# A change to a kernel

A Trainium2 kernel in raw Bass. Each change is traced through the code before it is run; then its result is given, and at the end why.

## The inputs

From the reference program:

~~~python
kernel_name = 'mk_flamingo_gated_d1_seqx_r4_b91f9f'
~~~

The reference program's inputs, by name, type and shape:

~~~text
x: float32 [4, 512, 512]
ctx_2048: float32 [4, 512, 512]
mask_Bx1xS2_ff0: float32 [4, 1, 512]
g_xattn: float32 [1]
g_ffn: float32 [1]
L0_ffn_U: float32 [8, 512, 64]
L0_ffn_V: float32 [8, 64, 512]
L0_ffn_W1: float32 [512, 512]
L0_ffn_b1: float32 [512]
L0_ffn_W2: float32 [512, 8]
L0_ffn_b2: float32 [8]
~~~

## The kernel

This version passes the check below. Lines that stand in the diff are not repeated here, as marked.

~~~python
from contextlib import ExitStack
import concourse.bass as bass
# ... lines 3 to 13 stand in the diff
AMAX_LEAST = 1e-12
# ... lines 15 to 21 stand in the diff
def gated_block(nc, x_in, ctx_in, mask_in, g_xattn, g_ffn, U_in, V_in, W1_in, b1_in, W2_in, b2_in, out):
    B, S, D = x_in.shape
    K, _, R = U_in.shape
    KR = K * R
    T = S // P
    C = D // P
    E = KR // P
    assert T == C == E == 4 and D == KR == 512 and ctx_in.shape[1] == D
    W = T * D
    HW = W // 2
    with ExitStack() as stack:
        def sb(name, shape, dt=F32):
            return stack.enter_context(nc.sbuf_tensor(name, shape, dt))
        def sem(name):
            return stack.enter_context(nc.semaphore(name))
        x = sb("x", [P, B * T, D])
        xn = sb("xn", [P, B, W])
        cx = sb("cx", [P, B, W])
# ... lines 40 to 59 stand in the diff
        b2 = sb("b2", [P, K])
        gates = sb("gates", [P, 2])
# ... lines 62 to 67 stand in the diff
        ve = sb("ve", [P, B + 1, T])
        root = sb("root", [P, B + 1, T])
# ... lines 70 to 85 stand in the diff
        top = sb("top", [P, T])
        low = sb("low", [P, T, K])
        ex = sb("ex", [P, T, K])
        tot = sb("tot", [P, T])
        rtot = sb("rtot", [P, T])
        alpha = sb("alpha", [P, T, K])
# ... lines 92 to 98 stand in the diff
            return turn[(T + t) % 3][:, :].rearrange("p (c s) -> p c s", s=P)
        def turn_y(t):
            return turn[(2 * T + t) % 3][:, :].rearrange("p (c s) -> p c s", s=P)
        x_loaded = [sem(f"x_loaded{b}") for b in range(B)]
# ... lines 103 to 117 stand in the diff
        root_ready = sem("root_ready")
# ... lines 119 to 129 stand in the diff
        xqT_ready = sem("xqT_ready")
        attn_ready = sem("attn_ready")
        x1_ready = sem("x1_ready")
        y_ready = sem("y_ready")
        y_turned = sem("y_turned")
        y_hi_ready = sem("y_hi_ready")
        y_lo_ready = sem("y_lo_ready")
        h_ready = sem("h_ready")
        relu_ready = sem("relu_ready")
        logits_ready = sem("logits_ready")
        low_ready = sem("low_ready")
        ex_ready = sem("ex_ready")
        vy_ready = sem("vy_ready")
        z_ready = sem("z_ready")
        z_turned = sem("z_turned")
        z_hi_ready = sem("z_hi_ready")
        z_lo_ready = sem("z_lo_ready")
        o_ready = sem("o_ready")
        result_ready = sem("result_ready")
        dve_done = sem("dve_done")
        block = stack.enter_context(nc.Block())
        @block.sync
        def _(sp):
            def load_x(b):
                sp.dma_start(x[:, b * T:(b + 1) * T, :],
                             x_in[b].rearrange("(t p) d -> p t d", p=P)).then_inc(x_loaded[b], 16)
# ... lines 156 to 173 stand in the diff
                    sp.dma_start(out[b, t * P:(t + 1) * P, :], x[:, b * T + t, :]).then_inc(out_stored, 16)
            sp.wait_ge(out_stored, 16 * B * T)
        @block.gpsimd
# ... lines 177 to 182 stand in the diff
                nc.gpsimd.affine_select(out=m[:, :], in_=m[:, :], compare_op=ALU.not_equal, fill=1.0, base=0,
                                        pattern=[[-1, P]], channel_multiplier=1).then_inc(consts_ready, 1)
            pool.wait_ge(consts_ready, 2)
            def inverse_root(n, slot):
# ... lines 187 to 216 stand in the diff
                inverse_root(B + b, B)
        @block.scalar
        def _(act):
            act.dma_start(gates[:, 0:1], g_xattn.unsqueeze(0).to_broadcast([P, 1])).then_inc(small_loaded, 16)
            act.dma_start(gates[:, 1:2], g_ffn.unsqueeze(0).to_broadcast([P, 1])).then_inc(small_loaded, 16)
            act.dma_start(b2[:, :], b2_in.unsqueeze(0).to_broadcast([P, K])).then_inc(small_loaded, 16)
# ... lines 223 to 231 stand in the diff
                for t in range(T):
# ... lines 233 to 263 stand in the diff
                act.wait_ge(ln_ready, B + b + 1)
                for t in range(T):
                    nc.scalar.activation(y[:, t, :], x[:, b * T + t, :], ACT.Identity,
                                         bias=nmr[:, B, t:t + 1], scale=rstd[:, B, t:t + 1]).then_inc(y_ready, 1)
            def hi_y(b):
                for t in range(T):
# ... lines 270 to 277 stand in the diff
            def exp_low(b):
                act.wait_ge(low_ready, b + 1)
                nc.scalar.activation(ex[:, :, :], low[:, :, :], ACT.Exp).then_inc(ex_ready, 1)
            def hi_z(b):
                for t in range(T):
# ... lines 283 to 307 stand in the diff
            done = [0]
            def link(ins):
                done[0] += 1
# ... lines 311 to 320 stand in the diff
                moments_end(slot)
            def moments_end(slot):
                for t in range(T):
                    join(T - 1)
                    link(v.bn_aggr(mv[:, slot, t, :], bn[:, t, :]))
                join()
                v.tensor_scalar(ve[:, slot, :], mv[:, slot, :, 1], LN_EPS, None, ALU.add).then_inc(var_ready, 1)
            def norms(n, slot):
                dve.wait_ge(root_ready, n + 1)
                dve.wait_ge(var_ready, n + 1)
                link(v.tensor_tensor(newt[:, :], root[:, slot, :], root[:, slot, :], ALU.mult))
                join()
                link(v.tensor_tensor(newt[:, :], newt[:, :], ve[:, slot, :], ALU.mult))
                join()
                link(v.tensor_scalar(newt[:, :], newt[:, :], -0.5, 1.5, ALU.mult, ALU.add))
                join()
                link(v.tensor_tensor(rstd[:, slot, :], root[:, slot, :], newt[:, :], ALU.mult))
                join()
                v.scalar_tensor_tensor(nmr[:, slot, :], mv[:, slot, :, 0], -1.0, rstd[:, slot, :],
                                       ALU.mult, ALU.mult).then_inc(ln_ready, 1)
            def x_max(b):
                dve.wait_ge(xn_ready, b + 1)
                link(v.tensor_reduce(amax[:, 0, b:b + 1], xn[:, b, :], AX.X, ALU.max, apply_absolute_value=True))
# ... lines 344 to 366 stand in the diff
                     .then_inc(ready, 1)
            xq2 = xq[:, :, :].rearrange("p t d -> p (t d)")
# ... lines 369 to 382 stand in the diff
                dve.wait_ge(x1_ready, T * b + t + 1)
                link(v.bn_stats(bn[:, t, :], xt))
            def lo_y(b, t):
                dve.wait_ge(y_hi_ready, T * b + t + 1)
                here = slice(t * P, (t + 1) * P)
                v.tensor_tensor(yT_lo[:, :, here], turn_y(t), yT_hi[:, :, here], ALU.subtract)\
                 .then_inc(y_lo_ready, 1)
            def softmax_down(b):
                dve.wait_ge(logits_ready, b + 1)
                lg = logits[:, 0:T * K].rearrange("p (t k) -> p t k", k=K)
                link(v.tensor_tensor(logit[:, :, :], lg, b2[:, :].unsqueeze(1).to_broadcast([P, T, K]), ALU.add))
                join()
                link(v.tensor_reduce(top[:, :], logit[:, :, :], AX.X, ALU.max))
                join()
                v.tensor_tensor(low[:, :, :], logit[:, :, :], top[:, :].unsqueeze(2).to_broadcast([P, T, K]),
                                ALU.subtract).then_inc(low_ready, 1)
            def softmax_up(b):
                dve.wait_ge(ex_ready, b + 1)
                link(v.tensor_reduce(tot[:, :], ex[:, :, :], AX.X, ALU.add))
                join()
                link(v.reciprocal(rtot[:, :], tot[:, :]))
                join()
                link(v.tensor_tensor(alpha[:, :, :], ex[:, :, :], rtot[:, :].unsqueeze(2).to_broadcast([P, T, K]),
                                     ALU.mult))
                join()
            def weigh(b, t):
                dve.wait_ge(vy_ready, T * b + t + 1)
                if t == 0:
                    dve.wait_ge(z_turned, T * b)
                v.scalar_tensor_tensor(z[:, t, :].rearrange("p (k r) -> p k r", r=R),
                                       prod[t][:, :].rearrange("p (k r) -> p k r", r=R), Z_DOWN,
                                       alpha[:, t, :].unsqueeze(2).to_broadcast([P, K, R]),
                                       ALU.mult, ALU.mult).then_inc(z_ready, 1)
            def lo_z(b, t):
                dve.wait_ge(z_hi_ready, T * b + t + 1)
                here = slice(t * P, (t + 1) * P)
                v.tensor_tensor(zT_lo[:, :, here], turn_z(t), zT_hi[:, :, here], ALU.subtract)\
                 .then_inc(z_lo_ready, 1)
            def add_ffn(b, t):
                dve.wait_ge(o_ready, T * b + t + 1)
# ... lines 423 to 442 stand in the diff
            link(v.reciprocal(wup[:, :], wpow[:, :]))
# ... lines 444 to 484 stand in the diff
                    quantise_x(b + 1)
                softmax_down(b)
                if ahead:
                    quantise_ctx(b + 1, (0,))
                softmax_up(b)
# ... lines 490 to 515 stand in the diff
            mm, transpose = nc.tensor.matmul, nc.tensor.transpose
            def turn_tile(dst, src, eye):
# ... lines 518 to 543 stand in the diff
                    elif b:
                        pe.wait_ge(y_lo_ready, T * (b - 1) + t + 2)
                    turn_tile(turn_x(t), xq[:, t, :], ident16[:, :]).then_inc(xq_turned, 1)
            def attend(b, t):
                if t == 0:
                    pe.wait_ge(cq_ready, 2 * b + 2)
                if b:
                    pe.wait_ge(z_ready, T * (b - 1) + t + 1)
                pe.wait_ge(xqT_ready, T * b + t + 1)
                for c in range(C):
                    last = mm(prod[t][:, :], xqT[:, c, t * P:(t + 1) * P], cq[:, c, :],
                              start=(c == 0), stop=(c == C - 1))
                last.then_inc(attn_ready, 1)
            def turn_y1(b, t):
                pe.wait_ge(y_ready, T * b + t + 1)
                if t == 3:
                    pe.wait_ge(y_lo_ready, T * b + 1)
                elif b:
                    pe.wait_ge(z_lo_ready, T * (b - 1) + t + 2)
                turn_tile(turn_y(t), y[:, t, :], ident[:, :]).then_inc(y_turned, 1)
            def hidden(b):
                pe.wait_ge(y_lo_ready, T * b + T)
                for e in range(C):
                    if b:
                        pe.wait_ge(result_ready, T * (b - 1) + e + 1)
# ... lines 569 to 588 stand in the diff
                    pe.wait_ge(z_lo_ready, T * b + 1)
                elif ahead:
                    pe.wait_ge(xqT_ready, T * (b + 1) + t + 2)
                turn_tile(turn_z(t), z[:, t, :], ident[:, :]).then_inc(z_turned, 1)
            def o_products(b, t, ahead):
                pe.wait_ge(z_lo_ready, T * b + t + 1)
                if ahead:
                    pe.wait_ge(x1_ready, T * (b + 1) + t + 1)
# ... lines 597 to 634 stand in the diff
_INS = ["x", "ctx_2048", "mask_Bx1xS2_ff0", "g_xattn", "g_ffn", "L0_ffn_U", "L0_ffn_V", "L0_ffn_W1", "L0_ffn_b1",
        "L0_ffn_W2", "L0_ffn_b2"]
def kernel(**inputs):
    import numpy as np
    import concourse.bacc as bacc
    from concourse.bass_utils import run_bass_kernel_spmd
    nc = bacc.Bacc("TRN2", target_bir_lowering=False, num_devices=1)
    arrays, args = {}, []
    for name in _INS:
        a = np.ascontiguousarray(inputs[name])
        arrays[f"in_{name}"] = a
        args.append(nc.dram_tensor(f"in_{name}", a.shape, mybir.dt.from_np(a.dtype), kind="ExternalInput").ap())
    out = nc.dram_tensor("out", arrays["in_x"].shape, F32, kind="ExternalOutput").ap()
    gated_block(nc, *args, out)
    result = run_bass_kernel_spmd(nc, [arrays], core_ids=[0])
    return result.results[0]["out"]
~~~

## The check

Each version is built for the chip and then run in the instruction-level simulator with its race detector on. The run must end, and the outputs must be finite and agree with the reference within bounds. A version can fail by a data race, a semaphore race, a deadlock, NaN or inf, wrong values, a read of memory that it has not written, or a refusal by the build. The simulator fills memory that was never written with NaN and refuses most reads of bytes that still belong to an earlier tile. The race detector takes semaphore waits and drains, with what follows from them, as order. Queue order serves between TensorE's matmuls and transposes, except in the row-tile case below; on another engine it does not order a compute instruction's write after an earlier compute instruction's read, whatever the distance. It also counts as data races, when nothing orders them, two engines on one PSUM bank and 32-partition quadrant, reads included; two matmuls from different row tiles of one tiling mode into one bank and quadrant; and two Pool instructions in which different Q7 cores both read or both write the same 16 partitions, the cores being counted from each operand's start partition. A wait on an engine's compute instruction covers its earlier compute instructions. Most reads of SBUF or PSUM bytes last written under another tensor's name are refused, padding included.

## Change 1, to the kernel above

~~~diff
--- before.py
+++ after.py
@@ -3,11 +3,12 @@
 from concourse import mybir
 F32 = mybir.dt.float32
 F16 = mybir.dt.float16
+BF16 = mybir.dt.bfloat16
+U16 = mybir.dt.uint16
 U32 = mybir.dt.uint32
 ALU = mybir.AluOpType
 ACT = mybir.ActivationFunctionType
 AX = mybir.AxisListType
-ABSMAX = bass.bass_isa.ReduceOp.absmax
 P = 128
 FP8_MAX = 448.0
 FP8_LEAST = 2.0 ** -6
@@ -15,7 +16,8 @@
 LN_EPS = 1e-5
 KEEP4 = 2.0 ** 20
 EXPONENT = 0x7F800000
-HALF = 0x00400000
+EXPONENT16 = 0x7F80
+HALF16 = 0x0040
 WEIGHT_TOP = 2.0 ** 14
 WEIGHT_LEAST = 2.0 ** -100
 Z_DOWN = 2.0 ** -9
@@ -40,20 +42,22 @@
         xq = sb("xq", [P, T, D], F16)
         cq = sb("cq", [P, C, D], F16)
         xqT = sb("xqT", [P, C, S], F16)
-        magic = sb("magic", [P, 2, HW])
+        magic = sb("magic", [P, 2, W], BF16)
         shifted = sb("shifted", [P, 2, HW])
         y = sb("y", [P, T, D])
         yT_hi = sb("yT_hi", [P, C, S], F16)
         yT_lo = sb("yT_lo", [P, C, S], F16)
         hT = sb("hT", [P, C, S])
         z = sb("z", [P, T, KR])
-        zT_hi = sb("zT_hi", [P, E, S], F16)
-        zT_lo = sb("zT_lo", [P, E, S], F16)
+        zT = sb("zT", [P, 2, E, S], F16)
+        zT_hi, zT_lo = zT[:, 0], zT[:, 1]
         W1_hi, W1_lo = sb("W1_hi", [P, C, D], F16), sb("W1_lo", [P, C, D], F16)
         VT_hi, VT_lo = sb("VT_hi", [P, C, KR], F16), sb("VT_lo", [P, C, KR], F16)
         UT_hi, UT_lo = sb("UT_hi", [P, E, D], F16), sb("UT_lo", [P, E, D], F16)
-        W1_raw, V_raw, U_raw = hT, z, y
-        U_raw4 = U_raw[:, :, :].rearrange("p c (k r) -> p c k r", r=R)
+        W1_raw, V_raw, VT32 = hT[:, :, :], z[:, :, :], z[:, :, :]
+        U_raw = zT[:, :, :, :].rearrange("p a e s -> p (a e s)").bitcast(F32).rearrange("p (c q) -> p c q", q=KR)
+        U_raw4 = U_raw.rearrange("p c (k r) -> p c k r", r=R)
+        UT32 = xn[:, 0, :].rearrange("p (e d) -> p e d", d=D)
         tmask = sb("tmask", [P, B, D])
         W2 = sb("W2", [P, C, K])
         b1 = sb("b1", [P, C])
@@ -62,6 +66,7 @@
         tgates = sb("tgates", [P, 2])
         ident = sb("ident", [P, P])
         ident16 = sb("ident16", [P, P], F16)
+        ones = sb("ones", [3, P])
         minus_half = sb("minus_half", [P, T])
         bn = sb("bn", [P, T, 6])
         mv = sb("mv", [P, B + 1, T, 2])
@@ -70,16 +75,20 @@
         newt = sb("newt", [P, T])
         rstd = sb("rstd", [P, B + 1, T])
         nmr = sb("nmr", [P, B + 1, T])
-        wmax = sb("wmax", [P, 3])
-        wall = sb("wall", [P, 3])
+        wsum = sb("wsum", [P, 3])
+        wtop = sb("wtop", [3, 1])
+        wdiag = sb("wdiag", [3, 3])
         wpow = sb("wpow", [P, 3])
         wup = sb("wup", [P, 3])
         wdown = sb("wdown", [P, 3])
         amax = sb("amax", [P, 2, B])
         amax2 = sb("amax2", [P, 2])
+        atop = sb("atop", [2, 1])
+        adiag = sb("adiag", [2, 2])
         aall = sb("aall", [P, 2])
         qrec = sb("qrec", [P, 2])
         qscale = sb("qscale", [P, 2])
+        qscale20 = sb("qscale20", [P, 2])
         undo_a = sb("undo_a", [P, 1])
         undo_o = sb("undo_o", [P, 1])
         logit = sb("logit", [P, T, K])
@@ -92,7 +101,7 @@
         prod = [stack.enter_context(nc.psum_tensor(f"prod{t}", [P, 512], F32)) for t in range(4)]
         turn = [stack.enter_context(nc.psum_tensor(f"turn{n}", [P, 512], F32)) for n in range(3)]
         logits = stack.enter_context(nc.psum_tensor("logits", [P, 512], F32))
-        banks8 = [*prod, *turn, logits]
+        top_turned, top_all = logits[:, 0:P], logits[:, P:2 * P]
         def turn_x(t):
             return turn[t % 3][:, :].bitcast(F16)[:, 0:D].rearrange("p (c s) -> p c s", s=P)
         def turn_z(t):
@@ -103,15 +112,20 @@
         ctx_loaded = [sem(f"ctx_loaded{b}") for b in range(B)]
         w_loaded = [sem(f"w_loaded{n}") for n in range(3)]
         small_loaded = sem("small_loaded")
+        mask_loaded = sem("mask_loaded")
         out_stored = sem("out_stored")
         consts_ready = sem("consts_ready")
         ones_laid = sem("ones_laid")
         gates_ready = sem("gates_ready")
-        wmax_ready = sem("wmax_ready")
+        w_summed = sem("w_summed")
+        wtop_turned = sem("wtop_turned")
+        wdiag_ready = sem("wdiag_ready")
         wall_ready = sem("wall_ready")
         wscale_ready = sem("wscale_ready")
-        w_turned = sem("w_turned")
-        w_scaled = sem("w_scaled")
+        v_turned = sem("v_turned")
+        v_out = sem("v_out")
+        u_turned = sem("u_turned")
+        u_out = sem("u_out")
         w_hi_ready = sem("w_hi_ready")
         w_lo_ready = sem("w_lo_ready")
         var_ready = sem("var_ready")
@@ -119,11 +133,14 @@
         ln_ready = sem("ln_ready")
         xn_ready = sem("xn_ready")
         amax_ready = sem("amax_ready")
+        atop_turned = sem("atop_turned")
+        adiag_ready = sem("adiag_ready")
         aall_ready = sem("aall_ready")
         mask_added = sem("mask_added")
         tmask_ready = sem("tmask_ready")
         qscale_ready = sem("qscale_ready")
-        scaled_ready = sem("scaled_ready")
+        x_scaled = sem("x_scaled")
+        ctx_scaled = sem("ctx_scaled")
         xq_ready = sem("xq_ready")
         cq_ready = sem("cq_ready")
         xq_turned = sem("xq_turned")
@@ -156,18 +173,17 @@
             def load_ctx(b):
                 sp.dma_start(cx[:, b, :].rearrange("p (c n) -> p c n", n=D),
                              ctx_in[b].rearrange("(c p) n -> p c n", p=P)).then_inc(ctx_loaded[b], 16)
-            sp.dma_start(W1_raw[:, :, :], W1_in.rearrange("(c p) e -> p c e", p=P)).then_inc(w_loaded[0], 16)
-            load_x(0)
-            sp.dma_start(V_raw[:, :, :], V_in.rearrange("k r d -> (k r) d").rearrange("(e p) d -> p e d", p=P))\
+            for b in range(B):
+                load_x(b)
+                load_ctx(b)
+            sp.dma_start(W1_raw, W1_in.rearrange("(c p) e -> p c e", p=P)).then_inc(w_loaded[0], 16)
+            sp.dma_start(V_raw, V_in.rearrange("k r d -> (k r) d").rearrange("(e p) d -> p e d", p=P))\
               .then_inc(w_loaded[1], 16)
-            load_x(1)
+            sp.dma_start(tmask[:, :, :].rearrange("p b d -> p (b d)"),
+                         mask_in.rearrange("b o d -> o (b d)").to_broadcast([P, B * D])).then_inc(mask_loaded, 16)
             for c in range(C):
                 sp.dma_start(U_raw4[:, c], U_in[:, c * P:(c + 1) * P, :].rearrange("k p r -> p k r"))\
                   .then_inc(w_loaded[2], 16)
-            for b in range(2, B):
-                load_x(b)
-            for b in range(B):
-                load_ctx(b)
             for b in range(B):
                 for t in range(T):
                     sp.wait_ge(result_ready, T * b + t + 1)
@@ -177,6 +193,7 @@
         def _(pool):
             for m in (ident, ident16):
                 nc.gpsimd.memset(m[:, :], 0.0).then_inc(ones_laid, 1)
+            nc.gpsimd.memset(ones[:, :], 1.0)
             nc.gpsimd.memset(minus_half[:, :], -0.5)
             pool.wait_ge(ones_laid, 2)
             for m in (ident, ident16):
@@ -187,30 +204,19 @@
                 pool.wait_ge(var_ready, n + 1)
                 nc.gpsimd.tensor_tensor(root[:, slot, :], ve[:, slot, :], minus_half[:, :], ALU.pow)\
                   .then_inc(root_ready, 1)
-            def lo_part(n, lo, scaled, hi):
-                pool.wait_ge(w_hi_ready, n + 1)
-                nc.gpsimd.tensor_tensor(lo, scaled, hi, ALU.subtract).then_inc(w_lo_ready, 1)
             def add_mask(b):
                 pool.wait_ge(xn_ready, b + 1)
-                xb = x[:, b * T:(b + 1) * T, :]
-                nc.gpsimd.tensor_tensor(xb, xb, tmask[:, b:b + 1, :].to_broadcast([P, T, D]), ALU.add)\
-                  .then_inc(mask_added, 1)
-            inverse_root(0, 0)
-            inverse_root(1, 1)
-            pool.wait_ge(wmax_ready, 3)
-            nc.gpsimd.partition_all_reduce(wall[:, :], wmax[:, :], P, ABSMAX).then_inc(wall_ready, 1)
-            inverse_root(2, 2)
+                for t in range(T):
+                    xt = x[:, b * T + t, :]
+                    nc.gpsimd.tensor_tensor(xt, xt, tmask[:, b, :], ALU.add).then_inc(mask_added, 1)
+            for b in range(B):
+                inverse_root(b, b)
             pool.wait_ge(gates_ready, 1)
+            pool.wait_ge(mask_loaded, 16)
             nc.gpsimd.tensor_scalar(tmask[:, :, :], tmask[:, :, :], tgates[:, 0:1], 1.0, ALU.mult, ALU.mult)\
               .then_inc(tmask_ready, 1)
-            inverse_root(3, 3)
-            lo_part(0, W1_lo[:, :, :], W1_raw[:, :, :], W1_hi[:, :, :])
             pool.wait_ge(tmask_ready, 1)
             add_mask(0)
-            pool.wait_ge(amax_ready, 1)
-            nc.gpsimd.partition_all_reduce(aall[:, :], amax2[:, :], P, ABSMAX).then_inc(aall_ready, 1)
-            lo_part(1, VT_lo[:, :, :], V_raw[:, :, :], VT_hi[:, :, :])
-            lo_part(2, UT_lo[:, :, :], U_raw[:, :, :], UT_hi[:, :, :])
             inverse_root(B, B)
             for b in range(1, B):
                 add_mask(b)
@@ -223,9 +229,7 @@
             act.dma_start(b1[:, :], b1_in.rearrange("(c p) -> p c", p=P),
                           allow_slow_non_contiguous=True).then_inc(small_loaded, 16)
             act.dma_start(W2[:, :, :], W2_in.rearrange("(c p) k -> p c k", p=P)).then_inc(small_loaded, 16)
-            act.dma_start(tmask[:, :, :].rearrange("p b d -> p (b d)"),
-                          mask_in.rearrange("b o d -> o (b d)").to_broadcast([P, B * D])).then_inc(small_loaded, 16)
-            act.wait_ge(small_loaded, 6 * 16)
+            act.wait_ge(small_loaded, 5 * 16)
             nc.scalar.activation(tgates[:, :], gates[:, :], ACT.Tanh).then_inc(gates_ready, 1)
             def norm_x(b):
                 act.wait_ge(ln_ready, b + 1)
@@ -233,31 +237,22 @@
                     last = nc.scalar.activation(xn[:, b, t * D:(t + 1) * D], x[:, b * T + t, :], ACT.Identity,
                                                 bias=nmr[:, b, t:t + 1], scale=rstd[:, b, t:t + 1])
                 last.then_inc(xn_ready, 1)
-            def parts_of_turned(n, raw, hi):
-                act.wait_ge(w_turned, 4 * n)
-                for c in range(4):
-                    bank = banks8[4 * (n - 1) + c]
-                    nc.scalar.activation(raw[:, c, :], bank[:, :], ACT.Copy, scale=wup[:, n:n + 1])
-                    last = nc.scalar.activation(hi[:, c, :], bank[:, :], ACT.Copy, scale=wup[:, n:n + 1])
-                last.then_inc(w_hi_ready, 1)
-            norm_x(0)
-            norm_x(1)
-            act.wait_ge(wscale_ready, 1)
-            nc.scalar.activation(W1_raw[:, :, :], W1_raw[:, :, :], ACT.Copy, scale=wup[:, 0:1]).then_inc(w_scaled, 1)
-            act.wait_ge(w_scaled, 1)
-            nc.scalar.activation(W1_hi[:, :, :], W1_raw[:, :, :], ACT.Copy).then_inc(w_hi_ready, 1)
-            norm_x(2)
-            parts_of_turned(1, V_raw, VT_hi)
-            norm_x(3)
-            parts_of_turned(2, U_raw, UT_hi)
-            def scale_halves(b):
-                for which, src in ((0, xn), (1, cx)):
-                    for h in range(2):
-                        half = src[:, b, h * HW:(h + 1) * HW]
-                        nc.scalar.activation(half, half, ACT.Copy, scale=qscale[:, which:which + 1])\
-                          .then_inc(scaled_ready, 1)
-            def turn_out_x(b):
-                for t in range(T):
+            def sum_abs(n, raw, junk):
+                nc.scalar.activation(junk.bitcast(BF16), raw, ACT.Abs, accum_out=wsum[:, n:n + 1])\
+                  .then_inc(w_summed, 1)
+            def hi_part(n, hi, raw):
+                act.wait_ge(w_summed, n + 1)
+                nc.scalar.activation(hi[:, :, :], raw, ACT.Copy, scale=wup[:, n:n + 1]).then_inc(w_hi_ready, 1)
+            def scale_half(b, which, h):
+                if b:
+                    act.wait_ge((xq_ready, cq_ready)[which], 2 * b)
+                src = (xn, cx)[which][:, b, h * HW:(h + 1) * HW]
+                nc.scalar.activation(magic[:, which, h * HW:(h + 1) * HW], src, ACT.Copy,
+                                     scale=qscale20[:, which:which + 1])
+                nc.scalar.activation(src, src, ACT.Copy, scale=qscale[:, which:which + 1])\
+                  .then_inc((x_scaled, ctx_scaled)[which], 1)
+            def turn_out_x(b, tiles=range(T)):
+                for t in tiles:
                     act.wait_ge(xq_turned, T * b + t + 1)
                     nc.scalar.activation(xqT[:, :, t * P:(t + 1) * P], turn_x(t), ACT.Copy).then_inc(xqT_ready, 1)
             def norm_x1(b):
@@ -270,8 +265,8 @@
                     act.wait_ge(y_turned, T * b + t + 1)
                     nc.scalar.activation(yT_hi[:, :, t * P:(t + 1) * P], turn_y(t), ACT.Copy)\
                       .then_inc(y_hi_ready, 1)
-            def relu_h(b):
-                for c in range(C):
+            def relu_h(b, chunks):
+                for c in chunks:
                     act.wait_ge(h_ready, C * b + c + 1)
                     nc.scalar.activation(hT[:, c, :], prod[c][:, :], ACT.Relu,
                                          bias=b1[:, c:c + 1], scale=wdown[:, 0:1]).then_inc(relu_ready, 1)
@@ -283,25 +278,54 @@
                     act.wait_ge(z_turned, T * b + t + 1)
                     nc.scalar.activation(zT_hi[:, :, t * P:(t + 1) * P], turn_z(t), ACT.Copy)\
                       .then_inc(z_hi_ready, 1)
+            act.wait_ge(w_loaded[0], 16)
+            sum_abs(0, W1_raw, W1_hi[:, :, :])
+            for c in range(C):
+                act.wait_ge(v_turned, C)
+                last = nc.scalar.activation(VT32[:, c, :], prod[c][:, :], ACT.Copy)
+            last.then_inc(v_out, 1)
             act.wait_ge(qscale_ready, 1)
-            scale_halves(0)
-            turn_out_x(0)
-            scale_halves(1)
-            act.wait_ge(w_lo_ready, 3)
+            for which in (1, 0):
+                for h in range(2):
+                    scale_half(0, which, h)
+            act.wait_ge(v_out, 1)
+            sum_abs(1, VT32, VT_hi[:, :, :])
+            turn_out_x(0, (0, 1))
+            act.wait_ge(w_loaded[2], 16 * C)
+            sum_abs(2, U_raw, UT_hi[:, :, :])
+            turn_out_x(0, (2, 3))
+            act.wait_ge(wscale_ready, 1)
+            hi_part(0, W1_hi, W1_raw)
+            act.wait_ge(xq_ready, 2)
+            for e in range(E):
+                act.wait_ge(u_turned, e + 1)
+                nc.scalar.activation(UT32[:, e, :], prod[e][:, :], ACT.Copy).then_inc(u_out, 1)
             norm_x1(0)
             hi_y(0)
+            hi_part(1, VT_hi, VT32)
+            act.wait_ge(u_out, E)
+            hi_part(2, UT_hi, UT32)
+            act.wait_ge(w_lo_ready, 1)
             for b in range(B):
                 ahead = b + 1 < B
-                relu_h(b)
+                if ahead:
+                    scale_half(b + 1, 0, 0)
+                    scale_half(b + 1, 0, 1)
+                relu_h(b, (0, 1))
+                if ahead:
+                    scale_half(b + 1, 1, 0)
+                relu_h(b, (2, 3))
                 if ahead:
                     turn_out_x(b + 1)
                 exp_low(b)
+                if ahead:
+                    scale_half(b + 1, 1, 1)
+                if b == 0:
+                    act.wait_ge(w_lo_ready, 3)
                 hi_z(b)
                 if ahead:
                     norm_x1(b + 1)
                     hi_y(b + 1)
-                if b + 2 < B:
-                    scale_halves(b + 2)
         @block.vector
         def _(dve):
             v = nc.vector
@@ -311,10 +335,15 @@
                 ins.then_inc(dve_done, 1)
             def join(but=0):
                 dve.wait_ge(dve_done, done[0] - but)
-            def weight_max(n, raw):
-                dve.wait_ge(w_loaded[n], 16 * (1 if n < 2 else C))
-                v.tensor_reduce(wmax[:, n:n + 1], raw[:, :, :], AX.XY, ALU.max, apply_absolute_value=True)\
-                 .then_inc(wmax_ready, 1)
+            def lo_part(n, lo, raw, hi):
+                dve.wait_ge(w_hi_ready, n + 1)
+                v.scalar_tensor_tensor(lo[:, :, :], raw, wup[:, n:n + 1], hi[:, :, :], ALU.mult, ALU.subtract)\
+                 .then_inc(w_lo_ready, 1)
+            def over_partitions(n, top, diag, turned, ready):
+                dve.wait_ge(turned, 1)
+                link(v.tensor_reduce(top[:, :], top_turned[0:n, :], AX.X, ALU.max))
+                join()
+                v.tensor_scalar(diag[:, :], ident[0:n, 0:n], top[:, :], None, ALU.mult).then_inc(ready, 1)
             def moments(b, slot):
                 for t in range(T):
                     link(v.bn_stats(bn[:, t, :], x[:, b * T + t, :]))
@@ -344,23 +373,23 @@
             def ctx_max(b):
                 dve.wait_ge(ctx_loaded[b], 16)
                 link(v.tensor_reduce(amax[:, 1, b:b + 1], cx[:, b, :], AX.X, ALU.max, apply_absolute_value=True))
-            def quantise(dst, src, count, halves, ready):
+            def quantise(dst, src, which, halves, scaled, count, ready):
                 k = len(halves)
                 part = [slice(h * HW, (h + 1) * HW) for h in halves]
-                m = [magic[:, h, :] for h in halves]
+                m = [magic[:, which, p] for p in part]
                 for i in range(k):
-                    dve.wait_ge(scaled_ready, count + halves[i] + 1)
-                    link(v.tensor_scalar(m[i].bitcast(U32), src[:, part[i]].bitcast(U32), EXPONENT, HALF,
+                    dve.wait_ge(scaled, count + halves[i] + 1)
+                    link(v.tensor_scalar(m[i].bitcast(U16), m[i].bitcast(U16), EXPONENT16, HALF16,
                                          ALU.bitwise_and, ALU.bitwise_or))
+                least = 1.5 * FP8_LEAST * KEEP4
                 for i in range(k):
                     join(k - 1)
-                    link(v.tensor_scalar(m[i], m[i], 1.5 * FP8_LEAST, KEEP4, ALU.max, ALU.mult))
+                    link(v.scalar_tensor_tensor(shifted[:, halves[i], :], m[i], least, src[:, part[i]],
+                                                ALU.max, ALU.add))
                 for i in range(k):
                     join(k - 1)
-                    link(v.tensor_tensor(shifted[:, halves[i], :], src[:, part[i]], m[i], ALU.add))
-                for i in range(k):
-                    join(k - 1)
-                    link(v.tensor_tensor(dst[:, part[i]], shifted[:, halves[i], :], m[i], ALU.subtract))
+                    link(v.scalar_tensor_tensor(dst[:, part[i]], m[i], least, shifted[:, halves[i], :],
+                                                ALU.max, ALU.subtract))
                 for i in range(k):
                     join(k - 1 - i)
                     v.tensor_scalar(dst[:, part[i]], dst[:, part[i]], FP8_MAX, -FP8_MAX, ALU.min, ALU.max)\
@@ -369,14 +398,13 @@
             cq2 = cq[:, :, :].rearrange("p c n -> p (c n)")
             def quantise_x(b, halves=(0, 1)):
                 dve.wait_ge(xq_turned, T * b)
-                quantise(xq2, xn[:, b, :], 4 * b, halves, xq_ready)
+                quantise(xq2, xn[:, b, :], 0, halves, x_scaled, 2 * b, xq_ready)
             def quantise_ctx(b, halves=(0, 1)):
                 dve.wait_ge(attn_ready, T * b)
-                quantise(cq2, cx[:, b, :], 4 * b + 2, halves, cq_ready)
+                quantise(cq2, cx[:, b, :], 1, halves, ctx_scaled, 2 * b, cq_ready)
             def add_attn(b, t):
                 dve.wait_ge(attn_ready, T * b + t + 1)
-                if t == 0:
-                    dve.wait_ge(mask_added, b + 1)
+                dve.wait_ge(mask_added, T * b + t + 1)
                 xt = x[:, b * T + t, :]
                 v.scalar_tensor_tensor(xt, prod[t][:, :], undo_a[:, :], xt, ALU.mult, ALU.add)\
                  .then_inc(x1_ready, 1)
@@ -423,20 +451,42 @@
                 xt = x[:, b * T + t, :]
                 v.scalar_tensor_tensor(xt, prod[t][:, :], undo_o[:, :], xt, ALU.mult, ALU.add)\
                  .then_inc(result_ready, 1)
-            weight_max(0, W1_raw)
             dve.wait_ge(x_loaded[0], 16)
             moments(0, 0)
-            weight_max(1, V_raw)
-            dve.wait_ge(x_loaded[1], 16)
-            moments(1, 1)
+            ctx_max(0)
             norms(0, 0)
-            weight_max(2, U_raw)
-            norms(1, 1)
-            dve.wait_ge(x_loaded[2], 16)
-            moments(2, 2)
-            x_max(0)
+            for b in range(1, B):
+                dve.wait_ge(x_loaded[b], 16)
+                moments(b, b)
+                ctx_max(b)
+                norms(b, b)
+                x_max(b - 1)
+            x_max(B - 1)
+            join()
+            v.tensor_reduce(amax2[:, :], amax[:, :, :], AX.X, ALU.max).then_inc(amax_ready, 1)
+            dve.wait_ge(consts_ready, 2)
+            over_partitions(2, atop, adiag, atop_turned, adiag_ready)
+            dve.wait_ge(aall_ready, 1)
+            link(v.tensor_scalar(aall[:, :], top_all[:, 0:2], AMAX_LEAST, None, ALU.max))
+            join()
+            link(v.reciprocal(qrec[:, :], aall[:, :]))
+            join()
+            v.tensor_scalar(qscale20[:, :], qrec[:, :], -FP8_MAX, KEEP4, ALU.mult, ALU.mult).then_inc(qscale_ready, 1)
+            v.tensor_scalar(qscale[:, :], qrec[:, :], -FP8_MAX, None, ALU.mult).then_inc(qscale_ready, 1)
+            link(v.tensor_scalar(aall[:, :], aall[:, :], 1.0 / FP8_MAX, None, ALU.mult))
+            dve.wait_ge(gates_ready, 1)
+            join()
+            link(v.tensor_tensor(undo_a[:, :], aall[:, 0:1], aall[:, 1:2], ALU.mult))
+            join()
+            link(v.tensor_tensor(undo_a[:, :], undo_a[:, :], tgates[:, 0:1], ALU.mult))
+            quantise_ctx(0)
+            quantise_x(0, (0,))
+            quantise_x(0, (1,))
+            add_attn(0, 0)
+            over_partitions(3, wtop, wdiag, wtop_turned, wdiag_ready)
+            add_attn(0, 1)
             dve.wait_ge(wall_ready, 1)
-            link(v.tensor_scalar(wpow[:, :], wall[:, :], WEIGHT_LEAST, None, ALU.max))
+            link(v.tensor_scalar(wpow[:, :], top_all[:, 0:3], WEIGHT_LEAST, None, ALU.max))
             join()
             link(v.tensor_scalar(wpow[:, :].bitcast(U32), wpow[:, :].bitcast(U32), EXPONENT, None, ALU.bitwise_and))
             join()
@@ -444,41 +494,19 @@
             link(v.tensor_scalar(wdown[:, :], wpow[:, :], 1.0 / WEIGHT_TOP, None, ALU.mult))
             join()
             v.tensor_scalar(wup[:, :], wup[:, :], WEIGHT_TOP, None, ALU.mult).then_inc(wscale_ready, 1)
-            norms(2, 2)
-            dve.wait_ge(x_loaded[3], 16)
-            moments(3, 3)
-            x_max(1)
-            norms(3, 3)
-            x_max(2)
-            ctx_max(0)
-            x_max(3)
-            for b in range(1, B):
-                ctx_max(b)
-            join()
-            v.tensor_reduce(amax2[:, :], amax[:, :, :], AX.X, ALU.max).then_inc(amax_ready, 1)
-            dve.wait_ge(aall_ready, 1)
-            link(v.tensor_scalar(aall[:, :], aall[:, :], AMAX_LEAST, None, ALU.max))
-            join()
-            link(v.reciprocal(qrec[:, :], aall[:, :]))
-            join()
-            v.tensor_scalar(qscale[:, :], qrec[:, :], FP8_MAX, None, ALU.mult).then_inc(qscale_ready, 1)
-            quantise_x(0)
-            quantise_ctx(0)
-            dve.wait_ge(gates_ready, 1)
-            link(v.tensor_scalar(aall[:, :], aall[:, :], 1.0 / FP8_MAX, None, ALU.mult))
-            join()
-            link(v.tensor_tensor(undo_a[:, :], aall[:, 0:1], aall[:, 1:2], ALU.mult))
+            add_attn(0, 2)
+            add_attn(0, 3)
+            moments_end(B)
             link(v.scalar_tensor_tensor(undo_o[:, :], wdown[:, 1:2], 1.0 / Z_DOWN, wdown[:, 2:3], ALU.mult, ALU.mult))
             join()
-            link(v.tensor_tensor(undo_a[:, :], undo_a[:, :], tgates[:, 0:1], ALU.mult))
             link(v.tensor_tensor(undo_o[:, :], undo_o[:, :], tgates[:, 1:2], ALU.mult))
-            join()
-            for t in range(T):
-                add_attn(0, t)
-            moments_end(B)
+            dve.wait_ge(wscale_ready, 1)
+            lo_part(0, W1_lo, W1_raw, W1_hi)
             norms(B, B)
             for t in range(T):
                 lo_y(0, t)
+            lo_part(1, VT_lo, VT32, VT_hi)
+            lo_part(2, UT_lo, UT32, UT_hi)
             for b in range(B):
                 ahead = b + 1 < B
                 if ahead:
@@ -490,26 +518,28 @@
                 weigh(b, 0)
                 if ahead:
                     quantise_ctx(b + 1, (1,))
-                for t in range(1, T):
-                    weigh(b, t)
-                    lo_z(b, t - 1)
+                weigh(b, 1)
+                lo_z(b, 0)
+                weigh(b, 2)
+                lo_z(b, 1)
                 if ahead:
                     add_attn(b + 1, 0)
-                lo_z(b, T - 1)
-                if ahead:
-                    for t in range(1, T):
-                        add_attn(b + 1, t)
+                weigh(b, 3)
+                lo_z(b, 2)
+                if ahead:
+                    add_attn(b + 1, 1)
+                    add_attn(b + 1, 2)
+                lo_z(b, 3)
+                if ahead:
+                    add_attn(b + 1, 3)
                     moments_end(B)
                     norms(B + b + 1, B)
                 add_ffn(b, 0)
                 add_ffn(b, 1)
-                if ahead:
-                    lo_y(b + 1, 0)
-                    lo_y(b + 1, 1)
                 add_ffn(b, 2)
                 if ahead:
-                    lo_y(b + 1, 2)
-                    lo_y(b + 1, 3)
+                    for t in range(T):
+                        lo_y(b + 1, t)
                 add_ffn(b, 3)
         @block.tensor
         def _(pe):
@@ -518,26 +548,31 @@
                 for c in range(4):
                     last = transpose(dst[:, c, :], src[:, c * P:(c + 1) * P], eye)
                 return last
-            def three_pass(dst, a_hi, a_lo, m_hi, m_lo):
+            def three_pass(dst, a_hi, a_lo, m_hi, m_lo, between=()):
+                between = iter(between)
                 for c in range(4):
                     mm(dst, a_hi(c), m_hi(c), start=(c == 0), stop=False)
+                    next(between, None)
                     mm(dst, a_hi(c), m_lo(c), start=False, stop=False)
-                for c in range(4):
+                    next(between, None)
+                    next(between, None)
                     last = mm(dst, a_lo(c), m_hi(c), start=False, stop=(c == 3))
+                    next(between, None)
                 return last
+            def spread(src, n, top, diag, turned, wanted, ready):
+                transpose(top_turned[0:n, :], src, ident[:, :]).then_inc(turned, 1)
+                pe.wait_ge(wanted, 1)
+                mm(top_all[:, 0:n], ones[0:n, :], diag[:, :], start=True, stop=True).then_inc(ready, 1)
             pe.wait_ge(consts_ready, 2)
             pe.wait_ge(w_loaded[1], 16)
             for c in range(C):
                 for e in range(E):
-                    last = transpose(banks8[c][:, e * P:(e + 1) * P], V_raw[:, e, c * P:(c + 1) * P], ident[:, :])
-                last.then_inc(w_turned, 1)
-            pe.wait_ge(w_loaded[2], 16 * C)
-            for e in range(E):
-                for c in range(C):
-                    last = transpose(banks8[4 + e][:, c * P:(c + 1) * P], U_raw[:, c, e * P:(e + 1) * P], ident[:, :])
-                last.then_inc(w_turned, 1)
-            def turn_xq(b):
-                for t in range(T):
+                    last = transpose(prod[c][:, e * P:(e + 1) * P], V_raw[:, e, c * P:(c + 1) * P], ident[:, :])
+                last.then_inc(v_turned, 1)
+            pe.wait_ge(amax_ready, 1)
+            spread(amax2[:, :], 2, atop, adiag, atop_turned, adiag_ready, aall_ready)
+            def turn_xq(b, tiles=range(T)):
+                for t in tiles:
                     pe.wait_ge(xq_ready, 2 * b + t // 2 + 1)
                     if t == 3:
                         pe.wait_ge(xqT_ready, T * b + 1)
@@ -569,20 +604,18 @@
                     cols = slice(e * P, (e + 1) * P)
                     three_pass(prod[e][:, :], lambda c: W1_hi[:, c, cols], lambda c: W1_lo[:, c, cols],
                                lambda c: yT_hi[:, c, :], lambda c: yT_lo[:, c, :]).then_inc(h_ready, 1)
+            def v_products(b, t, between=()):
+                rows = slice(t * P, (t + 1) * P)
+                three_pass(prod[t][:, :], lambda c: yT_hi[:, c, rows], lambda c: yT_lo[:, c, rows],
+                           lambda c: VT_hi[:, c, :], lambda c: VT_lo[:, c, :], between).then_inc(vy_ready, 1)
             def logit_products(b):
-                if b:
-                    pe.wait_ge(low_ready, b)
                 for t in range(T):
                     for c in range(C):
-                        if t == 0:
-                            pe.wait_ge(relu_ready, C * b + c + 1)
                         last = mm(logits[:, t * K:(t + 1) * K], hT[:, c, t * P:(t + 1) * P], W2[:, c, :],
                                   start=(c == 0), stop=(c == C - 1))
-                last.then_inc(logits_ready, 1)
-            def v_products(b, t):
-                rows = slice(t * P, (t + 1) * P)
-                three_pass(prod[t][:, :], lambda c: yT_hi[:, c, rows], lambda c: yT_lo[:, c, rows],
-                           lambda c: VT_hi[:, c, :], lambda c: VT_lo[:, c, :]).then_inc(vy_ready, 1)
+                        if (t, c) == (T - 1, C - 1):
+                            last.then_inc(logits_ready, 1)
+                        yield
             def turn_z1(b, t, ahead):
                 pe.wait_ge(z_ready, T * b + t + 1)
                 if t == 3:
@@ -597,38 +630,58 @@
                 rows = slice(t * P, (t + 1) * P)
                 three_pass(prod[t][:, :], lambda c: zT_hi[:, c, rows], lambda c: zT_lo[:, c, rows],
                            lambda c: UT_hi[:, c, :], lambda c: UT_lo[:, c, :]).then_inc(o_ready, 1)
-            pe.wait_ge(w_hi_ready, 3)
-            turn_xq(0)
-            for t in range(T):
-                attend(0, t)
+            pe.wait_ge(v_out, 1)
+            turn_xq(0, (0, 1))
+            attend(0, 0)
+            attend(0, 1)
+            pe.wait_ge(w_summed, 3)
+            pe.wait_ge(aall_ready, 1)
+            pe.wait_ge(qscale_ready, 1)
+            spread(wsum[:, :], 3, wtop, wdiag, wtop_turned, wdiag_ready, wall_ready)
+            turn_xq(0, (2, 3))
+            attend(0, 2)
+            attend(0, 3)
+            for e in range(E):
+                pe.wait_ge(x1_ready, e + 1)
+                for c in range(C):
+                    last = transpose(prod[e][:, c * P:(c + 1) * P], U_raw[:, c, e * P:(e + 1) * P], ident[:, :])
+                last.then_inc(u_turned, 1)
             for t in range(T):
                 turn_y1(0, t)
-            pe.wait_ge(w_lo_ready, 3)
+            pe.wait_ge(w_lo_ready, 1)
+            pe.wait_ge(u_out, E)
             hidden(0)
             for b in range(B):
                 ahead = b + 1 < B
                 if ahead:
                     turn_xq(b + 1)
-                logit_products(b)
-                v_products(b, 0)
-                for t in range(1, T):
-                    v_products(b, t)
-                    turn_z1(b, t - 1, ahead)
+                if b:
+                    pe.wait_ge(low_ready, b)
+                else:
+                    pe.wait_ge(w_lo_ready, 2)
+                pe.wait_ge(relu_ready, C * (b + 1))
+                v_products(b, 0, logit_products(b))
+                v_products(b, 1)
+                turn_z1(b, 0, ahead)
+                v_products(b, 2)
+                turn_z1(b, 1, ahead)
                 if ahead:
                     attend(b + 1, 0)
-                turn_z1(b, T - 1, ahead)
-                if ahead:
-                    for t in range(1, T):
-                        attend(b + 1, t)
-                o_products(b, 0, ahead)
-                o_products(b, 1, ahead)
-                if ahead:
-                    turn_y1(b + 1, 0)
-                    turn_y1(b + 1, 1)
-                o_products(b, 2, ahead)
-                if ahead:
-                    turn_y1(b + 1, 2)
-                    turn_y1(b + 1, 3)
+                v_products(b, 3)
+                turn_z1(b, 2, ahead)
+                if ahead:
+                    attend(b + 1, 1)
+                    attend(b + 1, 2)
+                turn_z1(b, 3, ahead)
+                if ahead:
+                    attend(b + 1, 3)
+                if not b:
+                    pe.wait_ge(w_lo_ready, 3)
+                for t in range(3):
+                    o_products(b, t, ahead)
+                if ahead:
+                    for t in range(T):
+                        turn_y1(b + 1, t)
                 o_products(b, 3, ahead)
                 if ahead:
                     hidden(b + 1)
~~~

### Trace

1. The diff, in order.
- Constants: BF16, U16, EXPONENT16 and HALF16 replace HALF and ABSMAX.
- Buffers: `magic` becomes `[P, 2, W]` BF16. `zT` holds hi and lo halves and also U_raw. VT32 is `z` and UT32 is `xn[:, 0]`. New small tiles are `ones`, `wsum`, `wtop`, `wdiag`, `atop`, `adiag` and `qscale20`. `top_turned` and `top_all` are columns of the `logits` bank.
- Semaphores: w_summed, wtop_turned, wdiag_ready, v_turned, v_out, u_turned, u_out, atop_turned, adiag_ready, mask_loaded, x_scaled and ctx_scaled are new; scaled_ready, w_scaled and others go.
- SP: load order changes, and the mask load moves to SP.
- Pool: the all-reduces and lo parts go; `ones` is set; the mask is added per tile.
- ACT: `sum_abs`, `hi_part` and `scale_half` are new, and the order is rearranged.
- DVE: `lo_part`, `over_partitions` and a new `quantise` are added, and the prologue and steady loop are reordered.
- PE: V is turned into `prod`, `spread` is added, U is turned later, logits are interleaved with `v_products`, and the steady loop is reordered.

2. Space. `magic` was 2*1024*4 = 8192 bytes per partition and is now 2*2048*2 = 8192. `zT` is 2*4*512*2 = 8192, equal to the two old tiles. `U_raw` needs 4*512*4 = 8192 and fills it exactly. `ones` adds 512 bytes and the rest is tens of bytes, so growth is small.

3. Who writes `ones` before `spread` reads it? Pool's `memset(ones)` precedes the affine_selects that raise `consts_ready`, and PE runs `pe.wait_ge(consts_ready, 2)`. That wait covers Pool's earlier instructions. Closed.

4. The logits bank in the first spread. PE transposes amax2 to `logits[0:2, 0:128]` and raises atop_turned. DVE reduces after that wait, joins, writes `adiag` and raises adiag_ready. PE waits for it, then writes `top_all[:, 0:2]`. DVE reads after aall_ready. The second spread waits `qscale_ready, 1`, which the `qscale20` instruction raises; that comes after the read of `top_all` and two joins. The bank is handed over properly.

5. Operands of that matmul: K=2 with stationary `[2, 128]` and moving `[2, 2]`, giving `[128, 2]` fp32 in one bank. The sum over k of a diagonal gives each partition both maxima. The value is right, and PSUM receives fp32.

6. The scales. DVE issues:
`v.tensor_scalar(qscale20[:, :], ...).then_inc(qscale_ready, 1)`
`v.tensor_scalar(qscale[:, :], ...).then_inc(qscale_ready, 1)`
So qscale_ready is 1 once `qscale20` is written and 2 only once `qscale` is written. ACT runs `act.wait_ge(qscale_ready, 1)` and then `scale_half(0, 1, 0)`. Its first activation reads `qscale20[:, 1:2]`, covered at value 1. Its second reads `scale=qscale[:, which:which + 1]`. Does anything else hold that read until value 2?

7. For b = 0 the guard `if b:` skips the only wait inside `scale_half`. Between the wait for 1 and the second activation there is only the first activation. The earlier ACT waits (`v_turned`, `w_loaded[0]`) do not come from DVE after the qscale instruction. A wait covers an engine's earlier instructions, and `qscale` is the later one. Hence the write of `qscale` and ACT's read of it have no order between them. The first activation streams 1024 elements, so timing would usually let the small write land first, but that is no semaphore. This is a read-after-write race between two engines, present in the code on every schedule.

8. A second question in the same function: the first activation reads `src`, and the second, `nc.scalar.activation(src, src, ...)`, writes the same 1024 fp32 columns. No wait stands between them. The check says queue order on engines other than TensorE does not order a write after an earlier read. So each half also carries an unordered write after read on ACT. The removed code took the care of `act.wait_ge(w_scaled, 1)` between its dependent in-place and following steps; here nothing corresponds.

9. Is the sign right? qscale is negative, so src holds the negated scaled value. `magic` has its sign masked off by 0x7F80 and receives 0x0040, giving 1.5*2^e*2^20. `shifted = max(m, least) + src` and `dst = max(m, least) - shifted` give the rounded negated src, positive in sense again. Values close.

10. Prologue progress. PE: V transposes, first spread, turn_xq 0-1, attend 0-1, then a wait for w_summed 3. ACT reaches `sum_abs(2, ...)` after `turn_out_x(0, (0, 1))`, which needs xq_turned 2, already raised. DVE reaches `over_partitions(3, ...)` after add_attn(0, 0), which needs attn_ready 1 and mask_added 1. PE then waits wdiag_ready, which DVE raises before add_attn(0, 1). `turn_xq(0, (2, 3))` with t = 3 waits xqT_ready 1, met. No cycle.

11. Later prologue. U transposes wait x1_ready 1 to 4, raised by add_attn(0, 0..3) without needing the transposed U. DVE's `lo_part(0)` waits w_hi_ready 1, which ACT's hi_part(0) raises after wscale_ready. ACT copies U out, then `norm_x1(0)` waits ln_ready 5, raised by `norms(B, B)`. DVE's `lo_part(1)` and `(2)` wait w_hi_ready 2 and 3, raised after hi_y(0). No cycle.

12. Reused raw buffers. VT32 overwrites V_raw after v_turned 4, so all V transposes are done. UT32 overwrites `xn[:, 0]` after xq_ready 2, past the last read. `relu_h(0)` overwrites W1_raw after w_lo_ready 1. `hi_z(0)` overwrites U_raw after w_lo_ready 3, which follows the U transposes. `weigh(0, 0)` overwrites VT32 after vy_ready 1, and PE waited w_lo_ready 2 before it. These close.

13. Steady loop, b = 1. `scale_half(2, 0, 0)` waits xq_ready 4, both halves of x for b = 0 and 1, so `magic[:, 0]` is free. `quantise_x(2)` waits x_scaled 5 and 6, matching `2 * b + halves[i] + 1`. The counts agree. The last trip, b = 3, skips every `ahead` branch on ACT, DVE and PE alike.

14. Interleaved logits. `v_products(b, 0, logit_products(b))` makes 4 calls to `next` per c, 16 in all, equal to T*C. The last yields after raising logits_ready. Logits and prod[0] are different banks, so `start` in one does not clear bits of the other; the Trainium skill's PSUM page puts the cleared region at one bank.

15. Weighing. Nothing printed points to a refusal, a hang or wrong numbers. Two unordered pairs remain, both in `scale_half`: first met is either ACT's in-place write over the preceding read, or the read of `qscale` under a wait that only covers `qscale20`. The second needs no fine reading of the queue-order rule: the count 1 is met before `qscale` is written. The forecast is a data race in SBUF.

Verdict before the run: it fails with a data race (chance of passing: 4 in 100).

### Result

The version deadlocked.

~~~text
DeadlockException: Deadlock detected!
simulate(): machine quiescent with 37 timeline(s) still parked — deadlock:
  core 0 I-1071: parked on SemWait { wait: SyncWait { sync_type: semaphore, id: 132, ant_name: Some("amax_ready"), wait_mode: sem_ge_imm, wait_value: Some(1), wait_reg: None }, receive_overhead_ns: 29 }
  core 0 I-119: parked on SemWait { wait: SyncWait { sync_type: semaphore, id: 128, ant_name: Some("var_ready"), wait_mode: sem_ge_imm, wait_value: Some(3), wait_reg: None }, receive_overhead_ns: 35 }
  core 0 I-174: parked on SemWait { wait: SyncWait { sync_type: semaphore, id: 138, ant_name: Some("qscale_ready"), wait_mode: sem_ge_imm, wait_value: Some(1), wait_reg: None }, receive_overhead_ns: 8 }
[cut]
~~~

## Trying a fix

The message, which is cut, shows PE parked on amax_ready 1, Pool on var_ready 3 and ACT on qscale_ready 1. The change deleted norm_x(0) to norm_x(3) from ACT and put none back, so nothing raises xn_ready. DVE passes norms(1, 1), with var_ready at 2, and stops in x_max(0) at `dve.wait_ge(xn_ready, b + 1)`. It never raises var_ready 3, amax_ready or qscale_ready. A repair must issue the four calls before ACT waits for qscale_ready; after sum_abs(0, ...) serves, needing only ln_ready. Beyond the deadlock lie the two unordered pairs of steps 7 and 8: ACT must wait for qscale_ready 2, and the patch also makes each in-place copy in scale_half wait for the read before it.

~~~diff
--- before.py
+++ after.py
@@ -141,4 +141,5 @@
         qscale_ready = sem("qscale_ready")
         x_scaled = sem("x_scaled")
+        magic_laid = sem("magic_laid")
         ctx_scaled = sem("ctx_scaled")
         xq_ready = sem("xq_ready")
@@ -244,4 +245,5 @@
                 act.wait_ge(w_summed, n + 1)
                 nc.scalar.activation(hi[:, :, :], raw, ACT.Copy, scale=wup[:, n:n + 1]).then_inc(w_hi_ready, 1)
+            laid = [0]
             def scale_half(b, which, h):
                 if b:
@@ -249,5 +251,7 @@
                 src = (xn, cx)[which][:, b, h * HW:(h + 1) * HW]
                 nc.scalar.activation(magic[:, which, h * HW:(h + 1) * HW], src, ACT.Copy,
-                                     scale=qscale20[:, which:which + 1])
+                                     scale=qscale20[:, which:which + 1]).then_inc(magic_laid, 1)
+                laid[0] += 1
+                act.wait_ge(magic_laid, laid[0])
                 nc.scalar.activation(src, src, ACT.Copy, scale=qscale[:, which:which + 1])\
                   .then_inc((x_scaled, ctx_scaled)[which], 1)
@@ -281,9 +285,11 @@
             act.wait_ge(w_loaded[0], 16)
             sum_abs(0, W1_raw, W1_hi[:, :, :])
+            for b in range(B):
+                norm_x(b)
             for c in range(C):
                 act.wait_ge(v_turned, C)
                 last = nc.scalar.activation(VT32[:, c, :], prod[c][:, :], ACT.Copy)
             last.then_inc(v_out, 1)
-            act.wait_ge(qscale_ready, 1)
+            act.wait_ge(qscale_ready, 2)
             for which in (1, 0):
                 for h in range(2):
~~~

Each norm_x waits only for ln_ready, which DVE raises for tile b before x_max(b), so the prologue moves on and xn holds data before its maximum is taken. DVE raises qscale_ready twice without needing ACT between, so the wait for 2 ends. The new count rises once for each scale_half call and each wait follows its own increment. The remaining risk is a race or a value fault in the many later handovers, which no run has reached yet. Chance of passing: 80 in 100.

The patched version passed the check.

The run confirms that the patched version ends and passes every check; it was not run on a chip. The patch cures the hang and keeps the whole change. The wait for `qscale_ready` 2 and the `magic_laid` waits follow from the check's stated rules, but no run shown reports a race without them.

## Why change 1 failed

The rule comes from the code: a wait needs an increment that is issued, and a definition issues none. Before the change, ACT's four `norm_x` calls supplied both `xn` and the increments. For the scale, the check's rule decides: a count reached by an earlier DVE instruction does not cover a later one's write. A chip would hang too; the Trainium skill's hang page lists unsatisfiable semaphore waits first.

The trace in hindsight. No step visited the deleted calls. Step 1 says only that ACT's order is "rearranged", and step 10 lists "first spread" as done and then says "DVE reaches `over_partitions(3, ...)`", assuming `amax_ready` and everything before it. Pool's `add_mask(0)` needs the missing increment too. Step 10's progress and step 15's exclusion of a hang are therefore false, and so is the verdict of a data race: a search for cycles does not find a missing increment. Step 11's chain is never reached, and step 9's values assumed an `xn` that nothing fills before it is read.

Steps 6 and 7 are sound on the order: value 1 does not cover `qscale`. But ACT never gets past that wait in the failing version, so its run never meets that pair.

Step 8 follows the check's stated queue rule, but its pair is not reached in the failing version, and the patched version holds it apart with `magic_laid`. No run shown met that pair without a wait, so it is not borne out as a failure, and neither is step 15's naming of it as a possible first race. What a chip would do with that pair is left open.

To carry over. When a change rewrites or reorders an engine's program, list every removed call and count the remaining increments of its semaphore against the waits still issued; a helper that is still defined may no longer be called.
